# A change to a kernel

A Trainium2 kernel in raw Bass for eight cores. Each change is traced through the code before it is run; then its result is given, and at the end why.

## The inputs

From the reference program:

~~~python
kernel_name = 'mk_prb_d1_jaxref_1024_b3e958'
def setup_inputs(seed: int = 0):
    np.random.seed(seed)
    _w = jnp.asarray
    def _L0_attn_setup():
        import jax, jax.numpy as jnp
        import numpy as np
        EMBED_DIM = 1024
        NUM_HEADS = 16
        HEAD_DIM = EMBED_DIM // NUM_HEADS
        key = jax.random.key(seed)
        k1, k2, k3 = jax.random.split(key, 3)
        B, S, E = (2, 2048, EMBED_DIM)
        x = jax.random.normal(k1, (B, S, E), dtype=jnp.float32)
        w_qkv = jax.random.normal(k2, (3 * E, E), dtype=jnp.float32) * (1.0 / np.sqrt(E))
        w_out = jax.random.normal(k3, (E, E), dtype=jnp.float32) * (1.0 / np.sqrt(E))
        return {'x': x, 'w_qkv': w_qkv, 'w_out': w_out}
    _L0_attn_in = _L0_attn_setup()
    def _L0_ffn_setup():
        import jax, jax.numpy as jnp
        import numpy as np
        B, S, D, H, E, K = (4, 2048, 1024, 4096, 4, 2)
        key = jax.random.key(seed)
        ks = jax.random.split(key, 7)
        s1 = 1.0 / np.sqrt(D)
        s2 = 1.0 / np.sqrt(H)
        return {'x': jax.random.normal(ks[0], (B, S, D), jnp.float32), 'w1': jax.random.uniform(ks[1], (E, D, H), jnp.float32, -s1, s1), 'b1': jax.random.uniform(ks[2], (E, H), jnp.float32, -s1, s1), 'w2': jax.random.uniform(ks[3], (E, H, D), jnp.float32, -s2, s2), 'b2': jax.random.uniform(ks[4], (E, D), jnp.float32, -s2, s2), 'wr': jax.random.uniform(ks[5], (D, E), jnp.float32, -s1, s1), 'br': jax.random.uniform(ks[6], (E,), jnp.float32, -s1, s1)}
    _L0_ffn_in = _L0_ffn_setup()
    _d = {
        "L0_attn_x": _L0_attn_in["x"],
        "L0_attn_w_qkv": _L0_attn_in["w_qkv"],
        "L0_attn_w_out": _L0_attn_in["w_out"],
        "L0_ffn_w1": _L0_ffn_in["w1"],
        "L0_ffn_b1": _L0_ffn_in["b1"],
        "L0_ffn_w2": _L0_ffn_in["w2"],
        "L0_ffn_b2": _L0_ffn_in["b2"],
        "L0_ffn_wr": _L0_ffn_in["wr"],
        "L0_ffn_br": _L0_ffn_in["br"],
    }
    _x0 = _d["L0_attn_x"]
    _d["L0_attn_x"] = jax.random.normal(jax.random.fold_in(jax.random.key(seed), 1), (8, 2048, 1024), dtype=_x0.dtype)
    del _x0
    return _d
~~~

## The kernel

This version passes the check below. Parts that the changes do not touch are left out, as marked.

~~~python
import contextlib
import numpy as np
import concourse.bass as bass
import concourse.mybir as mybir
from concourse.bass_utils import run_bass_kernel_spmd
F32 = mybir.dt.float32
BF16 = mybir.dt.bfloat16
I32 = mybir.dt.int32
AF = mybir.ActivationFunctionType
ALU = mybir.AluOpType
AX = mybir.AxisListType
S = 2048
D = 1024
NE = 4
HID = 4096
NTS = 16
NDC = 8
NPAIR = 8
PITCH = 1152
FULL = 1024
CAP = 1088
ENGINES = ("sync", "gpsimd", "tensor", "vector", "scalar")
class _Plan:
    def __init__(self):
        self.blocks = [{e: [] for e in ENGINES}]
        self.conds = {}
    def brk(self, cond=None):
        self.blocks.append({e: [] for e in ENGINES})
        if cond is not None:
            self.conds[len(self.blocks) - 1] = cond
    def emit(self, eng, fn):
        self.blocks[-1][eng].append(fn)
    def choose(self, cond, arms):
        def two(e, eng, a, b):
            with e.If(cond(eng)):
                for f in a:
                    f(e)
            if b:
                with e.Else():
                    for f in b:
                        f(e)
        for eng in ENGINES:
            a, b = arms[0][eng], arms[1][eng]
            self.emit(eng, lambda e, eng=eng, a=a, b=b: two(e, eng, a, b))
    def run(self, nc):
        for k, blk_ops in enumerate(self.blocks):
            if not any(blk_ops[e] for e in ENGINES):
                continue
            cond = self.conds.get(k)
            def body(e, ops):
                if cond is None:
                    for f in ops:
                        f(e)
                else:
                    with e.If(cond(e)):
                        for f in ops:
                            f(e)
# ... lines 58 to 63 left out
def build_nc():
    nc = bass.Bass("TRN2", target_bir_lowering=False)
    x_h = nc.dram_tensor("x", [S, D], F32, kind="ExternalInput")
    wqk_h = nc.dram_tensor("wqk", [NPAIR, 128, 2048], F32, kind="ExternalInput")
    wv_h = nc.dram_tensor("wv", [2, 128, 4096], F32, kind="ExternalInput")
    wo_h = nc.dram_tensor("wo", [128, 8192], F32, kind="ExternalInput")
    w1_h = nc.dram_tensor("w1", [NE, D, HID], F32, kind="ExternalInput")
    b1_h = nc.dram_tensor("b1", [NE, HID], F32, kind="ExternalInput")
    w2_h = nc.dram_tensor("w2", [NE, HID, D], F32, kind="ExternalInput")
    b2_h = nc.dram_tensor("b2", [NE, D], F32, kind="ExternalInput")
    wr_h = nc.dram_tensor("wrt", [NE, D], F32, kind="ExternalInput")
    br_h = nc.dram_tensor("br", [NE], F32, kind="ExternalInput")
    y_h = nc.dram_tensor("y", [S, D], F32, kind="ExternalOutput")
    xn_h = nc.dram_tensor("xn_tm", [S, D], BF16, kind="Internal")
    base = (nc.sbuf_base + 31) // 32 * 32
    def at(name, shape, dt, off):
        return nc.alloc_sbuf_tensor_at(name, shape, dt, offset=base + off)
    top = [0]
    def small(name, shape, dt=F32):
        size = 2 if dt == BF16 else 4
        for s in shape[1:]:
            size *= s
        t = at(name, shape, dt, top[0])
        top[0] += (size + 31) // 32 * 32
        return t
    ident = small("ident", [128, 128])
    tri = small("tri", [128, 128])
    onesq = small("onesq", [128, 128])
    b1_sb = small("b1_sb", [128, 128])
    hfake = small("hfake", [128, 128], BF16)
    identb = small("identb", [128, 128], BF16)
    tri_bf = small("tri_bf", [128, 128], BF16)
    onz = small("onz", [128, 64], BF16)
    sel = small("sel", [128, 32])
    lowt = small("lowt", [128, 16])
    ceps = small("ceps", [128, 1])
    cneg8 = small("cneg8", [128, 1])
    c0125 = small("c0125", [128, 1])
    cneg1 = small("cneg1", [128, 1])
    cm05 = small("cm05", [128, 1])
    br_bc = small("br_bc", [128, 4])
    bst = small("bst", [128, 48])
    mv = small("mv", [128, 32])
    std_a = small("std_a", [128, 16])
    r_a = small("r_a", [128, 16])
    nmr_a = small("nmr_a", [128, 16])
    lraw = small("lraw", [128, 128])
    lgt = small("lgt", [128, 64])
    m1a = small("m1a", [128, 16])
    b1st = at("b1st", [32, 512], F32, top[0])
    cmpa = small("cmpa", [128, 256])
    cmpb = small("cmpb", [128, 256])
    cnt = small("cnt", [128, 64])
    mask2 = small("mask2", [128, 64])
    exa = small("exa", [128, 64])
    g2a = small("g2a", [128, 64])
    Sa = small("Sa", [128, 16])
    rSa = small("rSa", [128, 16])
    agate = small("agate", [128, 64])
    iot_i = at("iot_i", [128, 128], I32, top[0])
    coef = small("coef", [128, 128])
    tid_i = small("tid_i", [128, 16], I32)
    tid_f = small("tid_f", [128, 16])
    cumA = small("cumA", [128, 64])
    cumB = small("cumB", [128, 64])
    totf = small("totf", [128, 64])
    spf = small("spf", [128, 64])
    nef = small("nef", [128, 4])
    nmxf = small("nmxf", [128, 1])
    nmxi = small("nmxi", [128, 1], I32)
    nei = small("nei", [128, 4], I32)
    gateh = small("gateh", [128, 4])
    idx2 = small("idx2", [128, 2], I32)
    unf = small("unf", [128, 64])
    posf = small("posf", [128, 64])
    iotb = small("iotb", [128, 128], BF16)
    posi = small("posi", [128, 64], I32)
    hib = small("hib", [128, 64], BF16)
    lob = small("lob", [128, 64], BF16)
    g1b = small("g1b", [128, 64], BF16)
    g2b = small("g2b", [128, 64], BF16)
    g3b = small("g3b", [128, 64], BF16)
    idx_sb = small("idx_sb", [128, 64], I32)
    gate_sb = small("gate_sb", [128, 64])
    SMALL = 14080
    assert top[0] <= SMALL, top[0]
    o_xn, o_v, o_g, o_qk = SMALL, SMALL + 32768, SMALL + 65536, SMALL + 81920
    o_p = o_qk + 16384
    o_cat = o_p + 24576
    o_wv = o_cat + 32768
    o_wp = o_wv + 16384
    o_xg = o_wp + 8192
    xn_fm = at("xn_fm", [128, NDC * S], BF16, o_xn)
    v_sb = at("v_sb", [128, NTS * D], BF16, o_v)
    q_sb = [at(f"q{i}", [128, S], BF16, o_qk + 8192 * i) for i in range(2)]
    k_sb = [at(f"k{i}", [128, S], BF16, o_qk + 4096 + 8192 * i) for i in range(2)]
    p_sb = [at(f"p{i}", [128, 1024], BF16, o_g + 2048 * i) for i in range(4)]
    usb = [at(f"usb{i}", [128, 1024], F32, o_g + 8192 + 4096 * i) for i in range(2)]
    coefT = at("coefT", [128, S], BF16, o_p + 20480)
    cat = at("cat", [128, NPAIR * S], BF16, o_cat)
    wv = [at(f"wv{i}", [128, 4096], BF16, o_wv + 8192 * i) for i in range(2)]
    wo = at("wo_sb", [128, 8192], BF16, o_wv)
    wp = [at(f"wp{i}", [128, 2048], BF16, o_wp + 4096 * i) for i in range(2)]
    wr_bc = at("wr_bc", [128, 4096], F32, o_xg)
    junk = at("junk", [128, 1024], BF16, o_xg + 16384)
    ohB = at("ohB", [128, 64 * 80], BF16, o_xg)
    ohA = [at(f"ohA{i}", [128, 2048], BF16, o_xg + 10240 + 4096 * i) for i in range(2)]
    xt_off = [o_wv + 8192 + 4096 * t for t in range(2)] + [o_qk + 8192 + 4096 * t for t in range(2)] + \
        [o_p + 4096 * t for t in range(2, 6)] + [o_p + 4096 * t for t in range(2)] + \
        [o_cat + 4096 * t for t in range(2, 8)]
    xt = [at(f"xt{t}", [128, 2048], F32, xt_off[t]) if t % 2 == 0 else None for t in range(NTS)]
    xr = [at(f"xr{i}", [128, 1024], F32, o) for i, o in
          enumerate((o_wp, o_wp + 4096, o_p + 16384))]
    w1b = [at(f"w1b{i}", [128, 4096], BF16, o_xn + 8192 * i) for i in range(4)]
    h_sb = at("h_sb", [128, 16 * PITCH], BF16, o_v)
    gacc = at("gacc", [128, 1024], F32, o_v + 36864)
    c8 = at("c8", [8, 1024], F32, o_p + 16384)
    cst = at("cst", [128, 1024], BF16, o_wp + 6144)
    dst4 = [at(f"dst{i}", [128, 1024], F32, o_cat + 36864 + 4096 * i) for i in range(4)]
    gw = at("gw", [128, 4096], BF16, o_v + 40960)
    w2b = [at(f"w2b{i}", [128, 4096], BF16, o_qk + 8192 * i) for i in range(4)]
    yacc = at("yacc", [128, 9 * 1024], F32, o_cat)
    xg = at("xg", [128, 8 * PITCH], BF16, o_xg)
    xstA = [at(f"xstA{i}", [128, 1024], BF16, o_p + 8192 + 2048 * i) for i in range(4)]
    xstB = [at(f"xstB{i}", [128, 1024], BF16, o_cat + 36864 + 2048 * i) for i in range(9)]
    assert o_xg + 18432 <= nc.sbuf_top - base, (o_xg + 18432, nc.sbuf_top - base)
    def xtile(ts):
        return xt[ts - ts % 2][:, (ts % 2) * 1024:(ts % 2 + 1) * 1024]
    P01 = nc.alloc_psum_tensor("P01", [128, 1024], F32)
    P23 = nc.alloc_psum_tensor("P23", [128, 1024], F32)
    P45 = nc.alloc_psum_tensor("P45", [128, 1024], F32)
    P67 = nc.alloc_psum_tensor("P67", [128, 1024], F32)
    SB = [P01, P23]
    FB = [P67[:, 0:512], P67[:, 512:1024]]
    ctx = contextlib.ExitStack()
    names = ["SX", "SWR", "SWO", "SWRB", "SB2", "ST", "SV", "SS", "SG", "SXT", "SGW"]
    for pre, n in (("SXD", 8), ("SWV", 2), ("SWQ", 2), ("SXR", 3), ("SY", 3), ("SA", 2),
                   ("SGA", 9), ("SWA", 4), ("SWB", 4), ("SCD", 4), ("SAH", 4), ("SAL", 2), ("SXN", 4)):
        names += [f"{pre}{i}" for i in range(n)]
    sem = {n: ctx.enter_context(nc.semaphore(n)) for n in names}
    C = {n: 0 for n in sem}
    P = _Plan()
    def W(eng, s, v):
        if v > 0:
            P.emit(eng, lambda e, s=s, v=v: e.wait_ge(sem[s], v))
    def I(eng, s, fn, n=1):
        if n >= 16 and C[s] > 0:
            W(eng, s, C[s])
        C[s] += n
        v = C[s]
        P.emit(eng, lambda e, fn=fn, s=s, n=n: fn(e).then_inc(sem[s], n))
        return v
    def E(eng, fn):
        P.emit(eng, fn)
    def VD(fn):
        E("vector", fn)
        E("vector", lambda v: v.drain())
# ... lines 221 to 232 left out
    def load_wqk(hp):
        v_wq[hp] = I("gpsimd", f"SWQ{hp % 2}", lambda g: g.dma_start(wp[hp % 2][:], wqk_h.ap()[hp]), 16)
    def load_wv(i):
        I("gpsimd", f"SWV{i}", lambda g: g.dma_start(wv[i][:], wv_h.ap()[i]), 16)
# ... lines 237 to 250 left out
    def _consts2(g):
# ... lines 252 to 261 left out
        g.tensor_copy(iotb[:], iot_i[:])
        for e_ in range(NE):
            g.memset(sel[:, e_ * 8 + e_:e_ * 8 + e_ + 1], 1.0 / 32.0)
        g.affine_select(out=tri[:], in_=tri[:], compare_op=ALU.is_gt, fill=0.0,
# ... lines 266 to 278 left out
    def bias_columns():
        W("tensor", "SX", v_b1)
        v_t = 0
        for e_ in range(NE):
            v_t = I("tensor", "ST", lambda t, e_=e_: t.transpose(
                P45[0:128, e_ * 32:(e_ + 1) * 32], b1st[0:32, e_ * 128:(e_ + 1) * 128], ident[0:32, 0:32]))
        W("scalar", "ST", v_t)
        return I("scalar", "SS", lambda s: s.activation(b1_sb[:], P45[:, 0:128], AF.Identity))
# ... lines 287 to 295 left out
    mv3 = mv[:].rearrange("p (t c) -> p t c", c=2)
    def group(key, pre, mms, evict):
        def gen():
            b = bank_i[0] % 2
            bank_i[0] += 1
            W("tensor", *guard[b])
            for s, v in pre():
                W("tensor", s, v)
            for i, fn in enumerate(mms):
                f = lambda t, fn=fn: fn(t, FB[b])
                if i + 1 < len(mms):
                    E("tensor", f)
                else:
                    guard[b] = evict(FB[b], I("tensor", "ST", f))
                    done.add(key)
                yield
        return gen()
    def qk_group(hp, tt, isq, eng="vector"):
# ... lines 314 to 316 left out
        def pre():
            return [(f"SWQ{hp % 2}", v_wq[hp])] + [xn_ev[ts] for ts in range(tt * 4, tt * 4 + 4)]
        mms = [lambda t, bank, dc=dc: t.matmul(
            bank, w[:, dc * 256 + o:dc * 256 + o + 128],
            xn_fm[:, dc * S + tt * 512:dc * S + (tt + 1) * 512],
            start=(dc == 0), stop=(dc == NDC - 1)) for dc in range(NDC)]
        def evict(bank, v):
            W("vector", "ST", v)
            if hp == 1 and tt == 0:
                E("vector", lambda d: d.drain())
            e = I("vector", "SV", lambda d: d.tensor_copy(dst[:, tt * 512:(tt + 1) * 512], bank))
            (q_ev if isq else k_ev)[(hp, tt)] = ("SV", e)
            return ("SV", e)
        return group(("q" if isq else "k", hp, tt), pre, mms, evict)
    def v_group(half, ts, on_act):
        def pre():
            return [(f"SWV{half}", 16), xn_ev[ts]]
        mms = [lambda t, bank, dc=dc: t.matmul(
            bank, xn_fm[:, dc * S + ts * 128:dc * S + (ts + 1) * 128],
            wv[half][:, dc * 512:(dc + 1) * 512],
            start=(dc == 0), stop=(dc == NDC - 1)) for dc in range(NDC)]
        def evict(bank, v):
            dst, src = v_sb[:, ts * D + half * 512:ts * D + (half + 1) * 512], bank
            if on_act:
                W("scalar", "ST", v)
                r = ("SS", I("scalar", "SS", lambda s: s.activation(dst, src, AF.Identity)))
            else:
                W("vector", "ST", v)
                r = ("SV", I("vector", "SV", lambda d: d.tensor_copy(dst, src)))
            v_ev[(half, ts)] = r
            return r
        return group(("v", half, ts), pre, mms, evict)
    def run_all(g):
        for _ in g:
            pass
    def logit(ts, k, half):
        if (ts, k, half) == (3, 0, 0):
            W("vector", "SWRB", v_wr)
            W("vector", "SWR", C["SWR"])
            W("vector", "SG", v_c2)
        if half == 0:
            E("vector", lambda v: v.drain())
        E("vector", lambda v: v.scalar_tensor_tensor(
            junk[:, half * 512:(half + 1) * 512], xtile(ts)[:, half * 512:(half + 1) * 512], mv[:, 2 * ts:2 * ts + 1],
            wr_bc[:, k * 1024 + half * 512:k * 1024 + (half + 1) * 512],
            ALU.subtract, ALU.mult,
            accum_out=lraw[:, half * 64 + ts * 4 + k:half * 64 + ts * 4 + k + 1]))
# ... lines 364 to 391 left out
    def norm_rows(ts, v_nm):
        W("scalar", "SS", v_nm)
        if ts >= 4:
            W("scalar", "ST", v_tr[ts - 4])
            W("scalar", f"SXN{ts % 4}", C[f"SXN{ts % 4}"])
        v_xn[ts] = I("scalar", "SS", lambda s: s.activation(
            xnb[ts % 4][:], xtile(ts), AF.Identity, bias=nmr_a[:, ts:ts + 1], scale=r_a[:, ts:ts + 1]))
        W("gpsimd", "SS", v_xn[ts])
        I("gpsimd", f"SXN{ts % 4}", lambda e: e.dma_start(
            xn_h.ap()[ts * 128:(ts + 1) * 128, :], xnb[ts % 4][:]), 16)
    def transpose_in(ts):
        tb = SB[ts % 2]
        W("tensor", "SS", v_xn[ts])
        W("tensor", *trg[ts % 2])
        for dc in range(NDC):
            fn = (lambda t, dc=dc: t.matmul(
                tb[:, dc * 128:(dc + 1) * 128], xnb[ts % 4][:, dc * 128:(dc + 1) * 128],
                identb[:], start=True, stop=True))
            if dc < NDC - 1:
                E("tensor", fn)
            else:
                v_tr[ts] = I("tensor", "ST", fn)
    def transpose_out(ts):
        eng = "vector" if ts % 2 == 0 else "scalar"
        W(eng, "ST", v_tr[ts])
        dst = bass.AP(xn_fm, ts * 128, [[NDC * S, 128], [S, NDC], [1, 128]])
        src = SB[ts % 2][:].rearrange("p (c t) -> p c t", t=128)
        if ts % 2 == 0:
            xn_ev[ts] = ("SV", I("vector", "SV", lambda v: v.tensor_copy(dst, src)))
        else:
            xn_ev[ts] = ("SS", I("scalar", "SS", lambda s: s.activation(dst, src, AF.Identity)))
        trg[ts % 2] = xn_ev[ts]
    v_nm = norm_stats(0)
    for j in range(9):
# ... lines 426 to 435 left out
        if 2 <= j < 8:
            for ts in (2 * j - 4, 2 * j - 3):
                run_all(v_group(0, ts, True))
            if j % 2 == 1 and j < 7:
                run_all(qk_group(0, (j - 3) // 2, False))
                run_all(qk_group(0, (j - 3) // 2, True))
        if j < 8:
# ... lines 443 to 458 left out
    def geom(i):
        hp, qt, kb = steps[i]
        jd = max(kb - 4 * qt, 0)
        blocks = [(kb, 128 * jd, 512 - 128 * jd, 0)]
        if jd == 2:
            blocks.append((kb + 1, 384, 128, 256))
        return hp, qt, kb, blocks, blocks[-1][2] + blocks[-1][3]
    def need(key):
        while key not in done:
            fill(1)
    def emit_qk(i):
        hp, qt, kb, blocks, n = geom(i)
# ... lines 471 to 493 left out
        hp, qt, kb, blocks, n = geom(i)
# ... lines 495 to 507 left out
    def emit_av(i):
        hp, qt, kb, blocks, n = geom(i)
# ... lines 510 to 532 left out
        if kb % 2 or end:
            if kb == 1:
                W("tensor", *last_u[1])
            if end:
                two = [(p,) + blk for blk in blocks]
            else:
                two = [(p_sb[(i - 1) % 4],) + geom(i - 1)[3][0], (p,) + blocks[0]]
            sums = [(2 * (kk % 2) + h, 0, src, h, qo, m, o, kk == 0 or (kk == 1 and qt > 0), kk >= 4 * qt + 2)
                    for src, kk, qo, m, o in two for h in range(2)]
            if qt == 0 and kb == 1:
                sums[2:2] = [(2 + h, 32, two[0][0], h, 0, 512, 0, True, False) for h in range(2)]
            for k, (g, z, src, h, qo, m, o, st, sp) in enumerate(sums):
                fn = (lambda t, g=g, z=z, src=src, h=h, qo=qo, m=m, o=o, st=st, sp=sp: t.matmul(
                    P45[32 * g:32 * g + 32, 512 + qo:512 + qo + m], onz[:, z:z + 32],
                    src[:, h * 512 + o:h * 512 + o + m], start=st, stop=sp))
                if k + 1 == len(sums):
                    v_av[i] = I("tensor", "ST", fn)
                else:
                    E("tensor", fn)
        if end:
            n_u = hp * 4 + qt
            u = usb[n_u % 2]
            W("vector", "ST", v_val)
            if n_u >= 2:
                W("vector", *v_mult[divmod(n_u - 2, 4)])
            last_u[0] = ("SV", I("vector", "SV", lambda v: v.tensor_copy(u[:, 0:512], P45[:, 0:512])))
            W("vector", "ST", v_av[i])
            VD(lambda v: v.tensor_copy(u[0:64, 512:1024], P45[64:128, 512:1024]))
            last_u[1] = ("SV", I("vector", "SV", lambda v: v.tensor_tensor(
                u[0:64, 512:1024], P45[0:64, 512:1024], u[0:64, 512:1024], ALU.add)))
            copied = last_u[1]
            pend.append((i + 2, lambda: normalise(i + 3, hp, qt, u, copied)))
    def normalise(then, hp, qt, u, copied):
        W("scalar", *copied)
        v_ln = I("scalar", "SS", lambda s: s.activation(u[0:64, 512:1024], u[0:64, 512:1024], AF.Ln))
        W("scalar", "SS", v_ln)
        v_rx = 0
        for r in (64, 0):
            v_rx = I("scalar", "SS", lambda s, r=r: s.activation(
                u[r:r + 64, 512:1024], u[0:64, 512:1024], AF.Exp, scale=cneg1[0:64, 0:1]))
            if r:
                W("scalar", "SS", v_rx)
        eng, s = ("gpsimd", "SG") if hp < 3 else ("vector", "SV")
        def times():
            W(eng, "SS", v_rx)
            W(eng, *copied)
            v_mult[(hp, qt)] = (s, I(eng, s, lambda e: e.tensor_tensor(
                cat[:, hp * S + qt * 512:hp * S + (qt + 1) * 512], u[:, 0:512], u[:, 512:1024], ALU.mult)))
            u_read[0] = v_mult[(hp, qt)]
        later.append((then, times))
    fq = []
    popped = [0]
    def fill(n):
        while n > 0 and fq:
            try:
                next(fq[0])
                popped[0] += 1
                n -= 1
            except StopIteration:
                fq.pop(0)
        assert n <= 0 or not fq
    dveq = []
    for ts in (3, 2, 0, 1, 10, 11, 12, 13, 14, 15, 6, 7, 4, 5, 8, 9):
        for k in range(NE):
            for half in range(2):
                dveq.append(lambda ts=ts, k=k, half=half: logit(ts, k, half))
        if ts == 1:
            dveq.append(lambda: values_2())
    def values_2():
        E("vector", lambda v: v.drain())
        W("gpsimd", "SV", I("vector", "SV", lambda v: v.memset(cnt[:, 0:1], 0.0)))
        load_wv(1)
    lgt3 = lgt[:].rearrange("p (t k) -> p t k", k=4)
    rt = {}
    def r_logits():
        E("vector", lambda v: v.drain())
        VD(lambda v: v.tensor_tensor(lgt[:], lraw[:, 0:64], lraw[:, 64:128], ALU.add))
        VD(lambda v: v.tensor_tensor(lgt3, lgt3, bass.AP(r_a, 0, [[16, 128], [1, 16], [0, 4]]), ALU.mult))
        VD(lambda v: v.tensor_tensor(lgt3, lgt3, bass.AP(br_bc, 0, [[4, 128], [0, 16], [1, 4]]), ALU.add))
    def r_max():
        VD(lambda v: v.tensor_reduce(m1a[:], lgt3, AX.X, ALU.max))
        v_d = I("vector", "SV", lambda v: v.tensor_tensor(
            g2a[:].rearrange("p (t k) -> p t k", k=4), lgt3,
            bass.AP(m1a, 0, [[16, 128], [1, 16], [0, 4]]), ALU.subtract))
        W("scalar", "SV", v_d)
        rt["ex"] = I("scalar", "SS", lambda s: s.activation(exa[:], g2a[:], AF.Exp))
# ... lines 619 to 622 left out
    def r_cmp():
        E("vector", lambda v: v.tensor_tensor(cmpa4, l_j, l_e, ALU.is_gt))
        VD(lambda v: v.tensor_tensor(cmpb4, l_j, l_e, ALU.is_equal))
        VD(lambda v: v.tensor_tensor(cmpb4, cmpb4, bass.AP(lowt, 0, [[16, 128], [0, 16], [4, 4], [1, 4]]),
                                     ALU.mult))
        VD(lambda v: v.tensor_tensor(cmpa[:], cmpa[:], cmpb[:], ALU.add))
    def r_mask():
        VD(lambda v: v.tensor_reduce(cnt[:], cmpa[:].rearrange("p (q j) -> p q j", j=4), AX.X, ALU.add))
        VD(lambda v: v.tensor_single_scalar(mask2[:], cnt[:], 1.5, ALU.is_le))
    def r_gate():
        W("vector", "SS", rt["ex"])
        VD(lambda v: v.tensor_tensor(g2a[:], exa[:], mask2[:], ALU.mult))
        VD(lambda v: v.tensor_reduce(Sa[:], g2a[:].rearrange("p (t k) -> p t k", k=4), AX.X, ALU.add))
        VD(lambda v: v.reciprocal(rSa[:], Sa[:]))
    def r_gate2():
        VD(lambda v: v.tensor_tensor(
            agate[:].rearrange("p (t k) -> p t k", k=4), g2a[:].rearrange("p (t k) -> p t k", k=4),
            bass.AP(rSa, 0, [[16, 128], [1, 16], [0, 4]]), ALU.mult))
        coef3 = coef[:].rearrange("p (t k) -> p t k", k=8)
        E("vector", lambda v: v.memset(coef3[:, :, 4:8], 1.0))
        E("vector", lambda v: v.memset(coefT[:], 0.0))
        rt["coef"] = I("vector", "SV", lambda v: v.tensor_scalar(
            coef3[:, :, 0:4], agate[:].rearrange("p (t k) -> p t k", k=4), -1.0, 1.0, ALU.mult, ALU.add))
        fq.insert(1 if fq else 0, rank_group())
    def rank_group():
        def gen():
# ... lines 649 to 659 left out
            dveq[0:0] = [r_cum, r_slot, r_pos, r_hot, r_split] + [(lambda c=c: r_val(c)) for c in range(5)] + \
                [(lambda e_=e_, k=k: r_low(e_, k)) for e_ in range(NE) for k in range(4)]
            yield
        return gen()
    def r_cum():
        E("vector", lambda v: v.drain())
        E("vector", lambda v: v.tensor_copy(tid_f[:], tid_i[:]))
        VD(lambda v: v.tensor_copy(cumA[:], totf[:]))
        bufs = [cumA, cumB]
        for lev in range(4):
            d = 4 << lev
            src, dst = bufs[lev % 2], bufs[(lev + 1) % 2]
            E("vector", lambda v, src=src, dst=dst, d=d: v.tensor_copy(dst[:, 0:d], src[:, 0:d]))
            VD(lambda v, src=src, dst=dst, d=d: v.tensor_tensor(
                dst[:, d:64], src[:, d:64], src[:, 0:64 - d], ALU.add))
# ... lines 675 to 690 left out
    def r_pos():
        VD(lambda v: v.tensor_copy(posi[:], posf[:]))
        VD(lambda v: v.tensor_single_scalar(posi[:], posi[:], 7, ALU.arith_shift_right))
        VD(lambda v: v.tensor_copy(hib[:], posi[:]))
        VD(lambda v: v.scalar_tensor_tensor(lob[:], hib[:], -128.0, posf[:], ALU.mult, ALU.add))
        for tt in range(4):
            fq.insert(1 if fq else 0, coef_group(tt))
    def r_hot():
        W("vector", "SG", v_c2)
        VD(lambda v: v.tensor_tensor(
            hot[:].rearrange("p (q t) -> p q t", t=16), bass.AP(hib, 0, [[64, 128], [1, 64], [0, 16]]),
            bass.AP(iotb, 0, [[128, 128], [0, 64], [1, 16]]), ALU.is_equal))
    def r_split():
        VD(lambda v: v.tensor_copy(g1b[:], agate[:]))
        VD(lambda v: v.tensor_tensor(cumA[:], agate[:], g1b[:], ALU.subtract))
        VD(lambda v: v.tensor_copy(g2b[:], cumA[:]))
        VD(lambda v: v.tensor_tensor(cumB[:], cumA[:], g2b[:], ALU.subtract))
        VD(lambda v: v.tensor_copy(g3b[:], cumB[:]))
    def r_val(c):
        dst = bass.AP(ohB, c * 16, [[5120, 128], [80, 64], [1, 16]])
        src = hot[:].rearrange("p (q t) -> p q t", t=16)
        if c == 0:
            E("vector", lambda v: v.tensor_scalar(dst, src, tid_f[:, 0:1], None, ALU.mult))
        elif c == 1:
            E("vector", lambda v: v.tensor_tensor(
# ... lines 716 to 735 left out
    def oh_group(e_):
        def pre():
            return [("SV", rt[("low", e_)])]
        mms = [lambda t, bank, ts=ts: t.matmul(
            bank[:, 0:80], ohA[e_ % 2][:, ts * 128:(ts + 1) * 128],
            ohB[:, (ts * 4 + e_) * 80:(ts * 4 + e_ + 1) * 80],
            start=(ts == 0), stop=(ts == 15)) for ts in range(16)]
        def evict(bank, v):
            v_oh[e_] = v
            W("vector", "ST", v)
# ... lines 746 to 751 left out
            VD(lambda d: d.tensor_tensor(
                gate_sb[:, e_ * 16:(e_ + 1) * 16], cmpa[:, 96:112], cmpa[:, 64:80], ALU.add))
            if e_ == NE - 1:
                for half in range(2):
                    VD(lambda d, half=half: d.tensor_scalar(
# ... lines 757 to 761 left out
            return ("SV", rt["idx"])
        return group(("oh", e_), pre, mms, evict)
    def coef_group(tt):
        def gen():
# ... lines 766 to 787 left out
    def load_xr(ts):
        b = ts % 3
        if ts >= 3:
            W("sync", f"SY{b}", v_yst[ts - 3])
        v_xr[ts] = I("sync", f"SXR{b}", lambda e: e.dma_start(
            xr[b][:], x_h.ap()[ts * 128:(ts + 1) * 128, :]), 16)
    def store_y(ts, e):
        W("sync", "SV", e)
        v_yst[ts] = I("sync", f"SY{ts % 3}", lambda s: s.dma_start(
            y_h.ap()[ts * 128:(ts + 1) * 128, :], xr[ts % 3][:]), 16)
        if ts + 3 < NTS:
            load_xr(ts + 3)
    def o_group(ts, half):
        def pre():
            return [("SWO", 16), v_mult[(NPAIR - 1, ts // 4)]]
        mms = [lambda t, bank, ec=ec: t.matmul(
            bank, cat[:, ec * S + ts * 128:ec * S + (ts + 1) * 128],
            wo[:, ec * 1024 + half * 512:ec * 1024 + (half + 1) * 512],
            start=(ec == 0), stop=(ec == NDC - 1)) for ec in range(NDC)]
        def evict(bank, v):
            if half == 0:
                W("vector", f"SXR{ts % 3}", v_xr[ts])
            W("vector", "ST", v)
            e = I("vector", "SV", lambda d: d.tensor_tensor(
                xr[ts % 3][:, half * 512:(half + 1) * 512], bank,
                xr[ts % 3][:, half * 512:(half + 1) * 512], ALU.add))
            if half == 1:
                store_y(ts, e)
            return ("SV", e)
        return group(("o", ts, half), pre, mms, evict)
    w1v, w2v, xgv = {}, {}, {}
    def emit_w1(step, b):
        e_, u = divmod(step, 2)
        w1v[(step, b)] = I("gpsimd", f"SWA{b}", lambda g: g.dma_start(
            w1b[b][:].rearrange("p (dc hh) -> p dc hh", hh=512),
            w1_h.ap()[e_, :, u * 2048 + b * 512:u * 2048 + (b + 1) * 512]
            .rearrange("(dc p) hh -> p dc hh", p=128)), 16)
    def emit_w2(step, b):
        e_, u = divmod(step, 2)
        r0 = u * 2048 + b * 512
        w2v[(step, b)] = I("gpsimd", f"SWB{b}", lambda g: g.dma_start(
            w2b[b][:].rearrange("p (hc d2) -> p hc d2", d2=1024),
            w2_h.ap()[e_, r0:r0 + 512, :].rearrange("(hc p) d2 -> p hc d2", p=128)), 16)
    def gather(q, t, buf, free=0):
        W("gpsimd", "SXT", free)
        W("gpsimd", *u_read[0])
        return I("gpsimd", f"SGA{t}", lambda g: g.indirect_dma_start(
            buf[:], None, xn_h.ap(), bass.IndirectOffsetOnAxis(idx_sb[:, q:q + 1], 0)), 16)
    def transpose_rows(t, buf, v_ga):
        W("sync", f"SGA{t}", v_ga)
        C["SXT"] += 16
        E("sync", lambda s: s.dma_start_transpose(
            bass.AP(xg, t * 128, [[8 * PITCH, 128], [PITCH, 8], [1, 128]]), buf[:]).then_inc(sem["SXT"], 16))
    ne_reg = {}
    pair_fill = {hp: [] for hp in range(NPAIR)}
    for hp in range(NPAIR - 1):
        a = []
        for tt in range(4):
            a += [qk_group(hp + 1, tt, False), qk_group(hp + 1, tt, True)]
        if 1 <= hp <= 3:
            vs = [v_group(1, ts, False) for ts in ((), range(0, 5), range(5, 10), range(10, 16))[hp]]
            a = [x for q in range(4) for x in a[2 * q:2 * q + 2] + vs[q:q + 1]] + vs[4:]
        if hp == 0:
            late = []
            for ts in range(12, 16):
                late.append(v_group(0, ts, False))
            a = [qk_group(0, 2, False), qk_group(0, 2, True)] + late + \
                [qk_group(0, 3, False), qk_group(0, 3, True)] + a
        pair_fill[hp] = [(x, 8) for x in a]
    def cost(i):
        hp, qt, kb, blocks, n = geom(i)
        return 0.14 + 2 * n * 0.00095 + (2.0 if kb == 1 else 0.0)
# ... lines 860 to 865 left out
    for i in range(n_st):
        hp, qt, kb = steps[i]
# ... lines 868 to 906 left out
        if hp == 5 and qt == 3 and kb == 8:
            assert not dveq and ("oh", NE - 1) in done
            for eng in ENGINES:
                if eng != "vector":
                    W(eng, "SV", rt["idx"])
                E(eng, lambda e, eng=eng: ne_reg.__setitem__(
                    eng, [e.value_load(t) for t in [nei[0:1, k:k + 1] for k in range(NE)] + [nmxi[0:1, 0:1]]]))
            W("gpsimd", "SV", rt["idx"])
            for b in range(4):
# ... lines 916 to 943 left out
    DENSE = [(6, hc) for hc in (5, 9, 13)] + [(7, hc) for hc in (0, 2, 4, 6, 8, 11)]
    PH = [P45[:, 0:512], P45[:, 512:1024], P67[:, 0:512], P67[:, 512:1024]]
    PY = [P01, P23]
    WIDE = ([(t * 128, 128) for t in (0, 1, 2, 3)] + [(FULL, 64)] + [(t * 128, 128) for t in (4, 5, 6, 7)],
            [(0, 363), (363, 363), (726, 362)])
    EVEN = ([(t * 128, 128) for t in range(8)], [(0, 512), (512, 512)])
    def ffn(slot0, ntiles, first):
        state = {"h": 0, "y": 0, "a": 0, "c": 0, "gw": 0, "gwn": 0, "ts": 0}
        geluv, evict, auxev, hblk, ylast, gel = {}, {}, {}, {}, {}, {}
        def tile_q(e_, t):
            return e_ * 16 + slot0 // 128 + t
        def gathers(e_):
            return {t: gather(tile_q(e_, t), t, xstB[t], C["SXT"]) for t in range(ntiles)}
        def transposes(e_, v_ga):
            for t in range(ntiles):
                transpose_rows(t, xstB[t], v_ga[t])
            xgv[e_] = C["SXT"]
        def scatter(e_, t, v_st, part=0):
# ... lines 962 to 965 left out
            if part:
                r = slice(64 * part - 64, 64 * part)
                I("gpsimd", f"SAH{e_}", lambda g: g.indirect_dma_start(
                    y_h.ap(), bass.IndirectOffsetOnAxis(idx_sb[0:64, e_ * 16 + 8:e_ * 16 + 9], 0),
                    yacc[r, t * 1024:(t + 1) * 1024], None, compute_op=ALU.add), 16)
                return
            if t == 0 and e_ == 3:
# ... lines 973 to 975 left out
            I("gpsimd", "SA%d" % (t % 2), lambda g: g.indirect_dma_start(
                y_h.ap(), bass.IndirectOffsetOnAxis(idx_sb[:, q:q + 1], 0),
                yacc[:, t * 1024:(t + 1) * 1024], None, compute_op=ALU.add), 16)
        def emit_h(step, cols):
            e_, u = divmod(step, 2)
            if first and step == 0:
                E("scalar", lambda s: s.activation(hfake[:], b1_sb[:], AF.Gelu))
            if u == 0:
                W("tensor", "SXT", xgv[e_])
            for hc in range(16):
                b = hc // 4
                if hc % 4 == 0:
                    W("tensor", f"SWA{b}", w1v[(step, b)])
                v_g = 0
                for o, n in cols:
                    i = state["h"]
                    state["h"] += 1
                    bank = PH[i % 4]
                    if i - 4 in geluv:
                        W("tensor", "SS", geluv[i - 4])
                    for dc in range(NDC):
                        fn = (lambda t, b=b, hc=hc, dc=dc, o=o, n=n, bank=bank: t.matmul(
                            bank[:, 0:n],
                            w1b[b][:, dc * 512 + (hc % 4) * 128:dc * 512 + (hc % 4 + 1) * 128],
                            xg[:, dc * PITCH + o:dc * PITCH + o + n],
                            start=(dc == 0), stop=(dc == NDC - 1)))
                        if dc == NDC - 1:
                            v_g = I("tensor", "ST", fn)
                        else:
                            E("tensor", fn)
                    W("scalar", "ST", v_g)
                    col = e_ * 32 + u * 16 + hc
                    geluv[i] = I("scalar", "SS", lambda s, hc=hc, o=o, n=n, bank=bank, col=col: s.activation(
                        h_sb[:, hc * PITCH + o:hc * PITCH + o + n],
                        bank[:, 0:n], AF.Gelu, bias=b1_sb[:, col:col + 1]))
                    gel[(step, hc)] = geluv[i]
                if hc % 4 == 3:
                    hblk[(step, b)] = v_g
                if first and 1 <= step < 5 and hc in (2, 13):
                    W("tensor", "SGW", state["gwv"])
                    k = 2 * step - 2 + (hc == 13)
                    state["gw"] = g_rows([(j, 3 * 32 + k * 4 + j, gw, j * 1024, True, True)
                                          for j in range(4)], py_next, evict, hc == 13)
                    load_gw()
                if first and 1 <= step < 5 and hc == 14:
                    g_sum(NE - 1, C["SV"], py_next, evict)
                if first and (step, hc) in DENSE:
                    dense()
                if first and step == 0 and o_late:
                    o_tile(o_late.pop(0))
                if first and step == 0 and hc % 4 == 1:
                    W("gpsimd", "ST", v_g)
                    W("gpsimd", *u_read[0])
                    emit_w2(0, hc // 4)
                    if hc == 13:
                        load_gw()
        def py_next():
            i = state["y"]
            if i - 2 in evict:
                W("tensor", "SV", evict[i - 2])
            state["y"] += 1
            return i, PY[i % 2]
        def aux_next():
            i = state["a"]
            if i - 2 in auxev:
                W("tensor", "SV", auxev[i - 2])
            state["a"] += 1
            return i, (P45, P67)[i % 2]
        def g_rows(mms, nxt=None, ev=None, add=False):
            i, pt = (nxt or aux_next)()
            ev = auxev if ev is None else ev
            v_g = 0
            for half in range(2):
                for k, (grp, col, rhs, o, st, sp) in enumerate(mms):
                    fn = (lambda t, grp=grp, col=col, rhs=rhs, o=o, st=st, sp=sp, half=half: t.matmul(
                        pt[32 * grp:32 * grp + 32, half * 512:(half + 1) * 512],
                        bass.AP(hfake, col, [[128, 128], [0, 32]]),
                        rhs[:, o + half * 512:o + (half + 1) * 512], start=st, stop=sp))
                    if half == 1 and k == len(mms) - 1:
                        v_g = I("tensor", "ST", fn)
                    else:
                        E("tensor", fn)
            W("vector", "ST", v_g)
            if add:
                E("vector", lambda v: v.drain())
                ev[i] = I("vector", "SV", lambda v: v.tensor_tensor(gacc[:], pt[:], gacc[:], ALU.add))
            else:
                ev[i] = I("vector", "SV", lambda v: v.tensor_copy(gacc[:], pt[:]))
            return v_g
        def g_sum(e_, v_gacc, nxt=None, ev=None):
            i, pt = (nxt or aux_next)()
            ev = auxev if ev is None else ev
            W("tensor", "SV", v_gacc)
            v_g = 0
            for half in range(2):
                v_g = I("tensor", "ST", lambda t, half=half: t.matmul(
                    pt[0:8, half * 512:(half + 1) * 512], sel[:, e_ * 8:e_ * 8 + 8],
                    gacc[:, half * 512:(half + 1) * 512], start=True, stop=True))
            W("vector", "ST", v_g)
            if not state["c"]:
                W("vector", "SB2", 16)
            state["c"] = 1
            E("vector", lambda v: v.drain())
            ev[i] = I("vector", "SV", lambda v: v.tensor_tensor(c8[:], pt[0:8, :], c8[:], ALU.add))
        def o_tile(ts):
            i, pt = py_next()
            W("tensor", *v_mult[(NPAIR - 1, ts // 4)])
            v_o = 0
            for ec in range(NDC):
                for half in range(2):
                    fn = (lambda t, ec=ec, half=half: t.matmul(
                        pt[:, half * 512:(half + 1) * 512],
                        cat[:, ec * S + ts * 128:ec * S + (ts + 1) * 128],
                        wo[:, ec * 1024 + half * 512:ec * 1024 + (half + 1) * 512],
                        start=(ec == 0), stop=(ec == NDC - 1)))
                    if ec == NDC - 1 and half == 1:
                        v_o = I("tensor", "ST", fn)
                    else:
                        E("tensor", fn)
            W("vector", f"SXR{ts % 3}", v_xr[ts])
            W("vector", "ST", v_o)
            evict[i] = I("vector", "SV", lambda v: v.tensor_tensor(
                xr[ts % 3][:], pt[:], xr[ts % 3][:], ALU.add))
            store_y(ts, evict[i])
        def c_init():
            for b in range(3):
                W("vector", f"SY{b}", C[f"SY{b}"])
            E("vector", lambda v: v.memset(cst[:], 0.0))
            v_c8 = I("vector", "SV", lambda v: v.memset(c8[:], 0.0))
            W("sync", "SV", v_c8)
            I("sync", "SB2", lambda e: e.dma_start(c8[4:8, :], b2_h.ap()), 16)
            for b in range(3):
                W("gpsimd", f"SY{b}", C[f"SY{b}"])
        def load_gw():
            c = state["gwn"]
            if c == 8:
                return
            state["gwn"] += 1
            W("gpsimd", "ST", state["gw"])
            state["gwv"] = I("gpsimd", "SGW", lambda g: g.dma_start(
                gw[:].rearrange("p (hc d) -> p hc d", d=1024),
                w2_h.ap()[NE - 1, c * 512:(c + 1) * 512, :]
                .rearrange("(hc p) d -> p hc d", p=128)), 16)
        def c_final():
            E("vector", lambda v: v.drain())
            VD(lambda v: v.tensor_copy(cst[0:8, :], c8[:]))
            E("vector", lambda v: v.tensor_tensor(cst[32:40, :], c8[:], cst[0:8, :], ALU.subtract))
            state["cst"] = I("vector", "SV", lambda v: v.tensor_copy(cst[64:72, :], cst[0:8, :]))
            W("vector", "SXT", C["SXT"])
        def dense(aux=False):
            ts = state["ts"]
            state["ts"] += 1
            i, pt = aux_next() if aux else py_next()
            W("tensor", "SV", state["cst"])
            v_g = 0
            for half in range(2):
                v_g = I("tensor", "ST", lambda t, half=half: t.matmul(
                    pt[:, half * 512:(half + 1) * 512], coefT[0:96, ts * 128:(ts + 1) * 128],
                    cst[0:96, half * 512:(half + 1) * 512], start=True, stop=True))
            W("vector", "ST", v_g)
            W("vector", f"SCD{ts % 4}", C[f"SCD{ts % 4}"])
            ev = (auxev if aux else evict)
            ev[i] = I("vector", "SV", lambda v: v.tensor_copy(dst4[ts % 4][:], pt[:]))
            if ts == 0:
                W("gpsimd", "SA0", C["SA0"])
                W("gpsimd", "SA1", C["SA1"])
            W("gpsimd", "SV", ev[i])
            I("gpsimd", f"SCD{ts % 4}", lambda g: g.dma_start(
                y_h.ap()[ts * 128:(ts + 1) * 128, :], dst4[ts % 4][:], accum_op=ALU.add), 16)
        def last_tile(t):
            i, pt = py_next()
            q = tile_q(NE - 1, t)
            for half in range(2):
                c = slice(half * 512, (half + 1) * 512)
                v_y = 0
                for hc in range(16):
                    fn = (lambda tt, hc=hc, c=c: tt.matmul(
                        pt[:, c], h_sb[:, hc * PITCH + t * 128:hc * PITCH + t * 128 + 128],
                        w2b[hc // 4][:, (hc % 4) * 1024 + c.start:(hc % 4) * 1024 + c.stop],
                        start=(hc == 0), stop=(hc == 15)))
                    if hc == 15:
                        v_y = I("tensor", "ST", fn)
                    else:
                        E("tensor", fn)
                W("vector", "ST", v_y)
                yc = yacc[:, t * 1024 + half * 512:t * 1024 + (half + 1) * 512]
                evict[i] = I("vector", "SV", lambda v, c=c, yc=yc: v.scalar_tensor_tensor(
                    yc, pt[:, c], gate_sb[:, q:q + 1], yc, ALU.mult, ALU.add))
                W("gpsimd", "SV", evict[i])
                I("gpsimd", f"SAL{half}", lambda g, half=half, yc=yc: g.indirect_dma_start(
                    y_h.ap().rearrange("s (h c) -> (s h) c", h=2),
                    bass.IndirectOffsetOnAxis(idx2[:, half:half + 1], 0), yc, None, compute_op=ALU.add), 16)
        def emit_y(step, tiles):
            e_, u = divmod(step, 2)
            v_ga = 0
            last = len(tiles) - 1
            if first and step == 0:
                c_init()
            for p, (off, rows) in enumerate(tiles):
                t = off // 128
                if p == 1:
                    W("tensor", "SS", geluv[state["h"] - 1])
                if first and step < 6 and p == 1:
                    g_rows([(b, e_ * 32 + u * 16 + 4 * b + j, w2b[b], j * 1024, j == 0, j == 3)
                            for j in range(4) for b in range(4)])
                    v_ga = C["SV"]
                if first and step < 6 and p == 2:
                    g_sum(e_, v_ga)
                if first and step == 6 and 0 < p < 8:
                    dense(True)
                if first and step == 7 and p == last:
                    last_tile(t)
                    break
                i, pt = py_next()
                v_y = 0
                for hc in range(16):
                    b = hc // 4
                    if p == 0:
                        W("tensor", "SS", gel[(step, hc)])
                        if hc % 4 == 0:
                            W("tensor", f"SWB{b}", w2v[(step, b)])
                    if rows == 64 and hc % 2 == 0:
                        continue
                    for half in range(2):
                        for k in ((hc,) if rows == 128 else (hc - 1, hc)):
                            r = 0 if rows == 128 else 64 * (k % 2)
                            fn = (lambda tt, b=b, k=k, off=off, rows=rows, r=r, half=half, pt=pt: tt.matmul(
                                pt[r:r + rows, half * 512:(half + 1) * 512],
                                h_sb[:, k * PITCH + off:k * PITCH + off + rows],
                                w2b[b][:, (k % 4) * 1024 + half * 512:(k % 4) * 1024 + (half + 1) * 512],
                                start=(k * rows < 128), stop=((15 - k) * rows < 128)))
                            if hc == 15 and half == 1 and k == 15:
                                v_y = I("tensor", "ST", fn)
                            else:
                                E("tensor", fn)
                q = tile_q(e_, t)
                gate = gate_sb[:, q:q + 1] if rows == 128 else gateh[:, e_:e_ + 1]
                W("vector", "ST", v_y)
                if u == 0:
                    if p == 0:
                        W("vector", "SA0", C["SA0"])
                        W("vector", "SA1", C["SA1"])
                    evict[i] = I("vector", "SV", lambda v, t=t, gate=gate, pt=pt: v.tensor_scalar_mul(
                        yacc[:, t * 1024:(t + 1) * 1024], pt[:], gate))
                else:
                    evict[i] = I("vector", "SV", lambda v, t=t, gate=gate, pt=pt: v.scalar_tensor_tensor(
                        yacc[:, t * 1024:(t + 1) * 1024], pt[:], gate,
                        yacc[:, t * 1024:(t + 1) * 1024], ALU.mult, ALU.add))
                    scatter(e_, t, evict[i], int(rows == 64))
                    if len(tiles) == 9 and p == 6:
                        scatter(e_, 8, evict[i - 2], 2)
                ylast[step] = v_y
            if u == 1 and len(tiles) == 9:
                for eng in ("gpsimd", "vector"):
                    W(eng, f"SAH{e_}", C[f"SAH{e_}"])
            if auxev:
                W("tensor", "SV", max(auxev.values()))
            if first and step == 5:
                c_final()
        def expert(e_, tiles, cols):
            for step in (2 * e_, 2 * e_ + 1):
                v_ga = gathers(e_ + 1) if step % 2 == 1 and e_ < NE - 1 else None
                if step:
                    W("gpsimd", "ST", ylast[step - 1])
                    for b in range(4):
                        emit_w2(step, b)
                emit_h(step, cols)
                if v_ga:
                    W("sync", "ST", hblk[(step, 3)])
                    transposes(e_ + 1, v_ga)
                if step < 7:
                    for b in range(4):
# ... lines 1248 to 1250 left out
        def either(e_):
            kept = (C, state, geluv, evict, auxev, hblk, ylast, gel, w1v, w2v, xgv, v_xr, v_yst)
            before, late = [dict(d) for d in kept], list(o_late)
            arms, counts = [], []
            for shape in (WIDE, EVEN):
                for d, old in zip(kept, before):
                    d.clear()
                    d.update(old)
                o_late[:] = late
                main = P.blocks[-1]
                P.blocks[-1] = {e: [] for e in ENGINES}
# ... lines 1262 to 1277 left out
            geluv.update({k: C["SS"] for k in range(-4, 0)})
            evict.clear()
            evict.update({k: C["SV"] for k in range(-2, 0)})
            ylast[2 * e_ + 1] = C["ST"]
        if not first:
            for b in range(4):
                emit_w1(0, b)
            v_ga = gathers(0)
            transposes(0, v_ga)
            for b in range(4):
                emit_w2(0, b)
        for e_ in range(NE):
            if first:
                either(e_)
            else:
                expert(e_, *EVEN)
        if not first:
            W("gpsimd", "SA0", C["SA0"])
            W("gpsimd", "SA1", C["SA1"])
    def overflow():
        for eng in ENGINES:
            for s in C:
                if not s.startswith("SAH"):
                    W(eng, s, C[s])
        v_z = 0
        for e_ in range(NE):
            v_z = I("vector", "SV", lambda v, e_=e_: v.memset(gate_sb[0:64, e_ * 16 + 8:e_ * 16 + 9], 0.0))
        W("vector", "SV", v_z)
        ffn(FULL, (S - FULL) // 128, False)
    ffn(0, PITCH // 128, True)
    total = dict(C)
# ... lines 1309 to 1312 left out
    P.blocks[-1] = main
    P.choose(lambda eng: ne_reg[eng][NE] > CAP, (more, {e: [] for e in ENGINES}))
    for k in ("SA0", "SA1", "SAL0", "SAL1", "SCD0", "SCD1", "SCD2", "SCD3"):
        W("gpsimd", k, total[k])
    P.run(nc)
    return nc, ctx
_CACHE = {}
# ... lines 1320 to 1346 left out
~~~

## The check

Each version is built for the chip and then run in the instruction-level simulator with its race detector on. The run must end, and the outputs must be finite and agree with the reference within bounds. A version can fail by a data race, a semaphore race, a deadlock, NaN or inf, wrong values, a read of memory that it has not written, or a refusal by the build. The simulator fills memory that was never written with NaN and refuses most reads of bytes that still belong to an earlier tile.

## Change 1, to the kernel above

~~~diff
--- before.py
+++ after.py
@@ -107,6 +107,7 @@
     std_a = small("std_a", [128, 16])
     r_a = small("r_a", [128, 16])
     nmr_a = small("nmr_a", [128, 16])
+    o_route = top[0]
     lraw = small("lraw", [128, 128])
     lgt = small("lgt", [128, 64])
     m1a = small("m1a", [128, 16])
@@ -176,7 +177,7 @@
           enumerate((o_wp, o_wp + 4096, o_p + 16384))]
     w1b = [at(f"w1b{i}", [128, 4096], BF16, o_xn + 8192 * i) for i in range(4)]
     h_sb = at("h_sb", [128, 16 * PITCH], BF16, o_v)
-    gacc = at("gacc", [128, 1024], F32, o_v + 36864)
+    gaccs = [at(f"gacc{i}", [128, 1024], F32, o) for i, o in enumerate((o_v + 36864, o_route))]
     c8 = at("c8", [8, 1024], F32, o_p + 16384)
     cst = at("cst", [128, 1024], BF16, o_wp + 6144)
     dst4 = [at(f"dst{i}", [128, 1024], F32, o_cat + 36864 + 4096 * i) for i in range(4)]
@@ -567,7 +568,8 @@
         v_ln = I("scalar", "SS", lambda s: s.activation(u[0:64, 512:1024], u[0:64, 512:1024], AF.Ln))
         W("scalar", "SS", v_ln)
         v_rx = 0
-        for r in (64, 0):
+        late = hp >= 4
+        for r in (64, 0)[late:]:
             v_rx = I("scalar", "SS", lambda s, r=r: s.activation(
                 u[r:r + 64, 512:1024], u[0:64, 512:1024], AF.Exp, scale=cneg1[0:64, 0:1]))
             if r:
@@ -576,6 +578,8 @@
         def times():
             W(eng, "SS", v_rx)
             W(eng, *copied)
+            if late:
+                VD(lambda v: v.tensor_copy(u[64:128, 512:1024], u[0:64, 512:1024]))
             v_mult[(hp, qt)] = (s, I(eng, s, lambda e: e.tensor_tensor(
                 cat[:, hp * S + qt * 512:hp * S + (qt + 1) * 512], u[:, 0:512], u[:, 512:1024], ALU.mult)))
             u_read[0] = v_mult[(hp, qt)]
@@ -1015,10 +1019,10 @@
                     W("tensor", "SGW", state["gwv"])
                     k = 2 * step - 2 + (hc == 13)
                     state["gw"] = g_rows([(j, 3 * 32 + k * 4 + j, gw, j * 1024, True, True)
-                                          for j in range(4)], py_next, evict, hc == 13)
+                                          for j in range(4)], gaccs[1], py_next, evict, k > 0)
                     load_gw()
-                if first and 1 <= step < 5 and hc == 14:
-                    g_sum(NE - 1, C["SV"], py_next, evict)
+                if first and step == 4 and hc == 14:
+                    g_sum(NE - 1, gaccs[1], C["SV"], py_next, evict)
                 if first and (step, hc) in DENSE:
                     dense()
                 if first and step == 0 and o_late:
@@ -1041,7 +1045,7 @@
                 W("tensor", "SV", auxev[i - 2])
             state["a"] += 1
             return i, (P45, P67)[i % 2]
-        def g_rows(mms, nxt=None, ev=None, add=False):
+        def g_rows(mms, gacc, nxt=None, ev=None, add=False):
             i, pt = (nxt or aux_next)()
             ev = auxev if ev is None else ev
             v_g = 0
@@ -1062,7 +1066,7 @@
             else:
                 ev[i] = I("vector", "SV", lambda v: v.tensor_copy(gacc[:], pt[:]))
             return v_g
-        def g_sum(e_, v_gacc, nxt=None, ev=None):
+        def g_sum(e_, gacc, v_gacc, nxt=None, ev=None):
             i, pt = (nxt or aux_next)()
             ev = auxev if ev is None else ev
             W("tensor", "SV", v_gacc)
@@ -1177,10 +1181,10 @@
                     W("tensor", "SS", geluv[state["h"] - 1])
                 if first and step < 6 and p == 1:
                     g_rows([(b, e_ * 32 + u * 16 + 4 * b + j, w2b[b], j * 1024, j == 0, j == 3)
-                            for j in range(4) for b in range(4)])
+                            for j in range(4) for b in range(4)], gaccs[0], add=(u == 1))
                     v_ga = C["SV"]
-                if first and step < 6 and p == 2:
-                    g_sum(e_, v_ga)
+                if first and step < 6 and u == 1 and p == 2:
+                    g_sum(e_, gaccs[0], v_ga)
                 if first and step == 6 and 0 < p < 8:
                     dense(True)
                 if first and step == 7 and p == last:
~~~

### Trace

1. Hunks in order.
- `o_route = top[0]` records the offset just before `lraw`.
- `gacc` becomes `gaccs`: `gacc0` at the old `o_v + 36864`, `gacc1` at `o_route`, each 4096 bytes per partition.
- `normalise`: for `hp >= 4` the ScalarE Exp into `u[64:128]` is dropped.
- `times`: for those pairs a VectorE copy with a drain fills `u[64:128, 512:1024]`.
- `emit_h`: `g_rows` takes `gaccs[1]` and adds for `k > 0`; `g_sum` runs only at step 4, hc 14. Banks P01/P23, semaphores ST, SV, SGW.
- Signatures of `g_rows` and `g_sum` gain `gacc`.
- `emit_y`: `g_rows` on `gaccs[0]` adds when `u == 1`; `g_sum` runs only when `u == 1`. Banks P45/P67.

2. Which bytes does `gacc1` cover? Sizes from `lraw`: 512 ends at 512; `lgt` 256 at 768; `m1a` 64 at 832; `cmpa` 1024 at 1856 (`b1st` aliases its start and runs 2048 bytes to 2880); `cmpb` 1024 at 2880; `cnt` 3136; `mask2` 3392; `exa` 3648; `g2a` 3904; `Sa` 3968; `rSa` 4032; `agate` 4288. A 4096-byte tile therefore ends 64 bytes into `agate`. `iot_i`/`coef`, starting at 4288, and `gateh`, `idx2`, `nei`, `idx_sb` and `gate_sb` lie beyond it. The tile stays inside SMALL, and its start is a multiple of 32, legal for fp32.

3. Is any covered table still live at the first `gacc1` write, step 1 hc 2? `agate` is read by `r_gate2` and `r_split`; `cmpa` by the `oh` evictions (`cmpa[:, 96:112]`). All are finished by `assert not dveq and ("oh", NE - 1) in done` at hp 5, and VectorE issues these evictions itself, mostly with `VD`. `b1st` is read by the TensorE transposes of `bias_columns`, before `cmpa` was ever filled. `exa` is written by ScalarE, and `r_gate` waits `W("vector", "SS", rt["ex"])`. The unprinted parts of `rank_group`, `r_val`, `r_low`, `coef_group` and `oh_group` may read `mask2` or `agate`, but they too belong to routing; the `coef` groups read `coef`, outside the tile, as far as the name shows. The overflow pass reads `gate_sb`, `idx_sb` and registers, and calls no `g_rows`. No printed later reader remains.

4. First write of `gacc1`: step 1, hc 2 gives k = 2*1-2+0 = 0, so `tensor_copy(gacc[:], pt[:])` fills all 128 by 1024. Does `pt` have every row written? `grp` is j = 0..3, each `pt[32 * grp:32 * grp + 32]`, both halves, all with start=True, one quadrant each. Yes. hc 13 gives k = 1; step 2 gives 2, 3; step 3 gives 4, 5; step 4 gives 6, 7. All of these add. The chunks 0..7 of expert 3 each enter once.

5. Does one `g_sum` give the former total? It contracts with `sel[:, e_*8:e_*8+8]`, 1/32 in column `e_`, over all partitions. The operation is linear, so summing the rows first and contracting once gives the same value up to fp32 rounding. It runs at step 4 hc 14, after k = 7, waiting `C["SV"]`, which includes the last add. `c_final` comes after `emit_y` of step 5, so `c8` is complete for expert 3.

6. `gacc0`: step 0 p 1 copies (add False), step 1 p 1 adds, step 1 p 2 sums; likewise steps 2/3 and 4/5. Can bytes be lost between the two steps? `h_sb` is 16*1152*2 = 36864 bytes, ending exactly at `gacc0`; `gw` starts at `o_v + 40960`, exactly its end. `p_sb` overlaps but belongs to attention. The row work at hc 2 and 13 of step 1 formerly shared this tile; it now goes to `gacc1`, so the partial sum survives.

7. Same-engine read-after-write on the accumulators: the add branch puts `E("vector", lambda v: v.drain())` before reading. The copy for the next expert overwrites bytes that the old `g_sum` matmul read. VectorE had waited that matmul's ST value before adding into `c8`, so the write is ordered.

8. Aux banks: `g_rows` and `g_sum` formerly alternated P45, P67 within every step. With the new counts, expert 0 from a = 0: step 0 rows use i = 0 (P45), step 1 rows i = 1 (P67), step 1 sum i = 2 (P45). Could i = 1 meet hidden-layer data in P67? At p 1 the line `W("tensor", "SS", geluv[state["h"] - 1])` makes TensorE wait the last Gelu, which reads after all earlier ones in ScalarE's FIFO. i = 2 finds `auxev[0]` and waits for it. Before the next `emit_h`, `W("tensor", "SV", max(auxev.values()))` covers either parity. In step 6, `dense(True)` begins after the same Gelu wait, so either starting parity is harmless.

9. PY banks: steps 1 to 3 now take two extra `py_next` calls rather than three; step 4 still three. Each call waits `evict[i - 2]`, and `g_rows(..., py_next, evict, ...)` fills `evict[i]`. Does `scatter(e_, 8, evict[i - 2], 2)` still name the half tile? In WIDE that tile is p 4, and the call is at p 6; no `py_next` other than the tile's own falls between. Unaffected by the shift. Both arms of `either` make the same change in count; its count-levelling lines are left out, but they work from C.

10. Waits that leave with the removed sums: TensorE on SV, VectorE on ST, and the first `SB2` wait. The latter moves to step 1 p 2 through `if not state["c"]`, still before the first `c8` read, and within expert 0 in both arms. `c_final` comes much later. `load_gw` waits `state["gw"]`, the value returned by `g_rows`, so the `gw` reuse keeps its guard. `SGW` is still waited before each row job.

11. `normalise`, hp 4: `late` is a local bool, distinct from the outer list; `(64, 0)[True:]` is `(0,)`. Ln in place on `u[0:64]`, wait `v_ln`, Exp in place, giving 1/sum in `u[0:64]`. `v_rx` is that value. For hp 3, `[False:]` keeps both passes, and `if r` still waits before the in-place one.

12. `times`, hp >= 4: the engine is VectorE, since only hp < 3 uses GpSimd. It waits `v_rx` and `copied`, copies partitions 0..63 to 64..127, drains, then multiplies. A copy has one SBUF input, so quadrants of two inputs do not arise; the multiply has both inputs starting at partition 0. Is `u[64:128, 512:1024]` free? Its last reader was the multiply of n_u - 2; for n_u = 16 that is n_u 14, hp 3, also VectorE, and `W("vector", *v_mult[divmod(n_u - 2, 4)])` had been issued earlier. The next overwrite, at n_u + 2, waits this multiply. `gw` loads behind `u_read[0]`, set after it.

13. All call sites carry the new argument: two `g_rows` and two `g_sum`, positions matching. No `gacc[...]` reference survives outside those bodies in the printed lines.

14. Forecast: no fault is found. The riskiest access is `gacc1` over the routing tables, closed by the `assert not dveq and ("oh", NE - 1) in done` line; next is the changed P45/P67 parity, closed by the Gelu wait and the `max(auxev.values())` wait. A remaining doubt is an unprinted late reader of the tables. A pass is expected.

Verdict before the run: it passes the check (chance of passing: 87 in 100).

### Result

The version passed the check. It also gave the right result on a Trainium2 chip.

## Why change 1 passed

A near version failed with a data race:

~~~text
RaceCondition: Single-core race (core 0)
WRITE(gacc1_143) without proper synchronization with prior op WRITE(xstB6_167) that updates SGA6 to 32, but this WRITE only waited on SGA6 >= 16. The prior op is SDMA packets on SWDGE queue 0 (qPoolDynamic) engines 0,1,2,3,4,5,6,7,8,9,10,11,12,13,14,15 (#55 on engine 0).
Prior Instruction I-882 :  PL DMACopy out=[dt.bfloat16@xstB6_167_set:[[1024, 128], [1, 1024]]] in=[dt.bfloat16@xn_tm_set:[[1024, 2048], [1, 1024]], dt.int32@idx_sb_100_set+22:[[64, 128], [1, 1]], R[Pool_last_index]] queue=qPoolDynamic mode=Copy oob_is_err=True cce_op=AluOpType.bypass single_packet=False ant_dge_precooked=False  update:S[SGA6]+=16
[cut]
~~~

From that version to this one:

~~~diff
--- before.py
+++ after.py
@@ -108,4 +108,5 @@
     r_a = small("r_a", [128, 16])
     nmr_a = small("nmr_a", [128, 16])
+    o_route = top[0]
     lraw = small("lraw", [128, 128])
     lgt = small("lgt", [128, 64])
@@ -177,5 +178,5 @@
     w1b = [at(f"w1b{i}", [128, 4096], BF16, o_xn + 8192 * i) for i in range(4)]
     h_sb = at("h_sb", [128, 16 * PITCH], BF16, o_v)
-    gaccs = [at(f"gacc{i}", [128, 1024], F32, o) for i, o in enumerate((o_v + 36864, o_wp))]
+    gaccs = [at(f"gacc{i}", [128, 1024], F32, o) for i, o in enumerate((o_v + 36864, o_route))]
     c8 = at("c8", [8, 1024], F32, o_p + 16384)
     cst = at("cst", [128, 1024], BF16, o_wp + 6144)
~~~

The riskiest point is where the second accumulator lives. `gacc1` stays live from step 1, `hc` 2, to the `g_sum` at step 4, `hc` 14, while expert gathers land in `xstB`.

The near version put it at `o_wp`. Since `o_wp` is `o_cat` + 32768 + 16384 = `o_cat` + 49152, and `xstB[6]` starts at `o_cat` + 36864 + 6*2048 = `o_cat` + 49152, its 4096 bytes were exactly `xstB[6]` and `xstB[7]`. In `expert`, `gathers(e_ + 1)` is issued before `emit_h(step, cols)` on odd steps. The message shows this pair: `idx_sb_100_set+22` is 1*16 + 6, the gather for expert 1, tile 6. That gather raises SGA6 to 32, while the `gacc1` write had waited only for 16. The gathers of step 3 would also have landed on the partial sum (not run).

The line that prevents it is `enumerate((o_v + 36864, o_route))`. From `lraw`, 4096 bytes reach 64 bytes into `agate`. They hold routing scratch, whose printed uses end before the experts, under `assert not dveq and ("oh", NE - 1) in done`. No gather buffer lies there.

The deciding rule comes from the message: a later write to bytes that a DMA fills must be ordered after that DMA's completion, as a wait for its full count does. The Trainium skill's DMA page says the same of completion.

The trace in hindsight. The forecast was right. Steps 2 and 3 decided it: `gacc1` covers only finished routing tables. Step 2's sum recounts correctly, `agate` running from 4032 to 4288 with 64 bytes covered. The trace never set `gacc1` against the `xstB` gather buffers by name, but its byte map from `lraw` with the tile "inside SMALL" excludes them, since `xstB` starts far above.

Step 3 rested in part on the left-out `rank_group`, `r_val`, `r_low`, `coef_group` and `oh_group`, and step 9 on the left-out count-levelling in `either`. The pass settles both doubts for this run. Steps 4, 5, 6 and 8 close the accumulation, the contraction and the bank parity. Steps 11 and 12 close the VectorE copy.

To carry over. When an accumulator is moved onto reused SBUF and kept live across several steps, compute its byte range and compare it with every DMA landing buffer filled during its life, including gathers prefetched for the next expert.
